# A change to a kernel

A Trainium2 kernel in raw Bass. Each change is traced through the code before it is run; then its result is given, and at the end why.

## The reference

~~~python
import numpy as np
import jax
import jax.numpy as jnp
def _softmax(x, axis=-1):
    return jax.nn.softmax(x, axis=axis)
def _gelu(x):
    return jax.nn.gelu(x, approximate=True)
def _silu(x):
    return jax.nn.silu(x)
def _sigmoid(x):
    return jax.nn.sigmoid(x)
def _layernorm(x, axis=-1, eps=1e-05):
    m = jnp.mean(x, axis=axis, keepdims=True)
    v = jnp.var(x, axis=axis, keepdims=True)
    return (x - m) / jnp.sqrt(v + eps)
def _scatter_add(tgt, idx, src, axis=0):
    return tgt.at[idx].add(src)
def _segment_sum(src, seg, n):
    return jax.ops.segment_sum(src, seg, n)
kernel_name = 'mk_metaformer_d1_conv_nchw384_r2_755444'
def setup_inputs(seed: int=0):
    np.random.seed(seed)
    _w = jnp.asarray
    def _rec_inputs():
        import jax
        import jax.numpy as jnp
        _gk = jax.random.key(seed)
        x = -0.0002221 + 1 * jax.random.normal(jax.random.fold_in(_gk, 1), (16, 192, 32, 32), jnp.float32)
        return x
    x = _rec_inputs()
    def _L0_conv_setup():
        import jax, jax.numpy as jnp
        import numpy as np
        STRIDE = 1
        PAD = 3
        def _dwconv(x, w, stride, pad):
            C = x.shape[1]
            return jax.lax.conv_general_dilated(x, w, window_strides=(stride, stride), padding=[(pad, pad), (pad, pad)], dimension_numbers=('NCHW', 'OIHW', 'NCHW'), feature_group_count=C)
        key = jax.random.key(seed)
        k1, k2 = jax.random.split(key)
        x = jax.random.normal(k1, (16, 192, 32, 32), dtype=jnp.float32)
        k_sz = 7
        fan_out = 1 * k_sz * k_sz
        std = np.sqrt(2.0 / fan_out).astype(np.float32)
        weight = jax.random.normal(k2, (192, 1, k_sz, k_sz), dtype=jnp.float32) * std
        return {'x': x, 'weight': weight}
    _L0_conv_all = _L0_conv_setup()
    _L0_conv_in = {k: v for k, v in _L0_conv_all.items() if k in ('weight',)}
    del _L0_conv_all
    def _L0_ffn_setup():
        import jax, jax.numpy as jnp
        import numpy as np
        NUM_GROUPS = 5
        EPS = 1e-05
        QB = 128.0
        def _binarize_weights_groupwise(W):
            n_out = W.shape[0]
            gs = n_out // NUM_GROUPS
            Wb = jnp.zeros_like(W)
            for g in range(NUM_GROUPS):
                wg = W[g * gs:(g + 1) * gs]
                z = wg - wg.mean()
                ste = z + jax.lax.stop_gradient(jnp.sign(z) - z)
                Wb = Wb.at[g * gs:(g + 1) * gs].set(ste)
            return Wb
        def _quantize_activations_groupwise(x):
            n = x.shape[0]
            gs = n // NUM_GROUPS
            xq = jnp.zeros_like(x)
            for g in range(NUM_GROUPS):
                ag = x[g * gs:(g + 1) * gs]
                gamma = jnp.max(jnp.abs(ag))
                xq = xq.at[g * gs:(g + 1) * gs].set(jnp.clip(ag * QB / (gamma + EPS), -QB + EPS, QB - EPS))
            return xq
        def _bitlinear(x, W, b):
            Wb = _binarize_weights_groupwise(W)
            y = jnp.einsum('btc,oc->bto', x, Wb) + b
            return _quantize_activations_groupwise(y)
        key = jax.random.key(seed)
        k1, k2, k3, k4, k5 = jax.random.split(key, 5)
        B, T, C = (10, 1024, 192)
        H = 4 * C
        lim1 = 1.0 / np.sqrt(C)
        lim2 = 1.0 / np.sqrt(H)
        x = jax.random.normal(k1, (B, T, C), dtype=jnp.float32)
        W1 = jax.random.uniform(k2, (H, C), minval=-lim1, maxval=lim1, dtype=jnp.float32)
        b1 = jax.random.uniform(k3, (H,), minval=-lim1, maxval=lim1, dtype=jnp.float32)
        W2 = jax.random.uniform(k4, (C, H), minval=-lim2, maxval=lim2, dtype=jnp.float32)
        b2 = jax.random.uniform(k5, (C,), minval=-lim2, maxval=lim2, dtype=jnp.float32)
        return {'x': x, 'W1': W1, 'b1': b1, 'W2': W2, 'b2': b2}
    _L0_ffn_all = _L0_ffn_setup()
    _L0_ffn_in = {k: v for k, v in _L0_ffn_all.items() if k in ('W1', 'b1', 'W2', 'b2')}
    del _L0_ffn_all
    return {'x': x, 'L0_conv_weight': _L0_conv_in['weight'], 'L0_ffn_W1': _L0_ffn_in['W1'], 'L0_ffn_b1': _L0_ffn_in['b1'], 'L0_ffn_W2': _L0_ffn_in['W2'], 'L0_ffn_b2': _L0_ffn_in['b2']}
def reference(x, L0_conv_weight, L0_ffn_W1, L0_ffn_b1, L0_ffn_W2, L0_ffn_b2):
    import jax
    import jax.numpy as jnp
    def _L0_conv_ref(x, weight):
        import jax, jax.numpy as jnp
        import numpy as np
        STRIDE = 1
        PAD = 3
        def _dwconv(x, w, stride, pad):
            C = x.shape[1]
            return jax.lax.conv_general_dilated(x, w, window_strides=(stride, stride), padding=[(pad, pad), (pad, pad)], dimension_numbers=('NCHW', 'OIHW', 'NCHW'), feature_group_count=C)
        w_sym = (weight + jnp.rot90(weight, k=1, axes=(2, 3)) + jnp.rot90(weight, k=2, axes=(2, 3)) + jnp.rot90(weight, k=3, axes=(2, 3))) * 0.25
        return _dwconv(x, w_sym, STRIDE, PAD)
    def _L0_ffn_ref(x, W1, b1, W2, b2):
        import jax, jax.numpy as jnp
        import numpy as np
        NUM_GROUPS = 5
        EPS = 1e-05
        QB = 128.0
        def _binarize_weights_groupwise(W):
            n_out = W.shape[0]
            gs = n_out // NUM_GROUPS
            Wb = jnp.zeros_like(W)
            for g in range(NUM_GROUPS):
                wg = W[g * gs:(g + 1) * gs]
                z = wg - wg.mean()
                ste = z + jax.lax.stop_gradient(jnp.sign(z) - z)
                Wb = Wb.at[g * gs:(g + 1) * gs].set(ste)
            return Wb
        def _quantize_activations_groupwise(x):
            n = x.shape[0]
            gs = n // NUM_GROUPS
            xq = jnp.zeros_like(x)
            for g in range(NUM_GROUPS):
                ag = x[g * gs:(g + 1) * gs]
                gamma = jnp.max(jnp.abs(ag))
                xq = xq.at[g * gs:(g + 1) * gs].set(jnp.clip(ag * QB / (gamma + EPS), -QB + EPS, QB - EPS))
            return xq
        def _bitlinear(x, W, b):
            Wb = _binarize_weights_groupwise(W)
            y = jnp.einsum('btc,oc->bto', x, Wb) + b
            return _quantize_activations_groupwise(y)
        h = _bitlinear(x, W1, b1)
        h = jax.nn.gelu(h, approximate=False)
        out = _bitlinear(h, W2, b2)
        return out
    def _gn(v, G=32, eps=1e-05):
        B_, C_, H_, W_ = v.shape
        g = v.reshape(B_, G, C_ // G, H_, W_)
        m = jnp.mean(g, axis=(2, 3, 4), keepdims=True)
        s = jnp.var(g, axis=(2, 3, 4), keepdims=True)
        return ((g - m) / jnp.sqrt(s + eps)).reshape(v.shape)
    def _ln_c(v, eps=1e-06):
        m = jnp.mean(v, axis=1, keepdims=True)
        s = jnp.var(v, axis=1, keepdims=True)
        return (v - m) / jnp.sqrt(s + eps)
    def _ln_t(v, eps=1e-05):
        m = jnp.mean(v, axis=-1, keepdims=True)
        s = jnp.var(v, axis=-1, keepdims=True)
        return (v - m) / jnp.sqrt(s + eps)
    def _to_tokens(v):
        B_, C_, H_, W_ = v.shape
        return v.reshape(B_, C_, H_ * W_).transpose(0, 2, 1)
    def _from_tokens(t, like):
        B_, C_, H_, W_ = like.shape
        return t.transpose(0, 2, 1).reshape(B_, C_, H_, W_)
    x = x + _L0_conv_ref(_ln_c(x), L0_conv_weight)
    t = _to_tokens(x)
    t = t + _L0_ffn_ref(_ln_t(t), L0_ffn_W1, L0_ffn_b1, L0_ffn_W2, L0_ffn_b2)
    x = _from_tokens(t, x)
    return x
_drawn_inputs = setup_inputs
def setup_inputs(seed=0):
    import zlib
    import numpy as np
    out = dict(_drawn_inputs(seed))
    spreads = {}
    factors = {'L0_ffn_b1': 8.0, 'L0_ffn_b2': 8.0}
    for name, (base, spread) in spreads.items():
        noise = np.random.default_rng([zlib.crc32(name.encode()), seed]).standard_normal(out[name].shape)
        drawn = base * np.exp(spread * noise) if base else spread * noise
        out[name] = jnp.asarray(drawn.astype(out[name].dtype))
    for name, factor in factors.items():
        out[name] = (out[name] * factor).astype(out[name].dtype)
    return out
~~~

## The kernel

This version passes the check below. Parts that the changes do not touch are left out, as marked.

~~~python
import concourse.bass as bass
from concourse import mybir
from contextlib import ExitStack
F32 = mybir.dt.float32
F16 = mybir.dt.float16
ALU = mybir.AluOpType
ACT = mybir.ActivationFunctionType
AX = mybir.AxisListType
RMAX = bass.bass_isa.ReduceOp.max
P = 128
B, C, H, W = 16, 192, 32, 32
PIX = H * W
HID = 4 * C
KS, PAD = 7, 3
GROUPS = 5
C1 = C - P
HALF = PIX // 2
QTR = HALF // 2
RB = 4
NB = H // RB
NN = B * NB
PAIRS = B // 2
SG = 16
NSG = C // SG
BLK = NN * SG
CG, CU = 4, 2
NCG, NCU = C // CG, C // CU
UW = 64
WW = 3 * CU * P
# ... lines 30 to 32 left out
MT = HID // P
MH = MT // 2
RP1 = HID // GROUPS // 3
RP2 = C // GROUPS
# ... lines 37 to 56 stand in the diff
    ctx = ExitStack()
    with ctx:
        arena = ctx.enter_context(nc.sbuf_tensor("arena", [P, ARENA], F32))
        def view(at, words, dt=F32):
            v = arena[:, at:at + words]
            return v if dt == F32 else v.bitcast(dt)
        def sb(name, shape, dt=F32):
            return ctx.enter_context(nc.sbuf_tensor(name, shape, dt))
        def sem(name):
            return ctx.enter_context(nc.semaphore(name))
        kz_d = nc.dram_tensor("kz_d", (RB, NCU, 3 * CU * UW * RB), F32).ap()
        park_d = nc.dram_tensor("park_d", (2 * (B - KEPT), P, RB * C), F32).ap()
        X1 = view(0, NN * C).rearrange("p (n c) -> p n c", n=NN)
        XB = NN * C
        XN = view(XB, C * NN).rearrange("p (c n) -> p c n", c=C)
# ... lines 72 to 84 stand in the diff
        w2w = view(at, GROUPS * HID).rearrange("p (g n) -> p g n", g=GROUPS)
        assert at + GROUPS * HID <= XB + 6 * BLK
# ... lines 87 to 115 stand in the diff
        wmean = sb("wmean", [P, 2 * GROUPS])
        am = sb("am", [P, GT])
        am2 = sb("am2", [P, GT])
        gm = sb("gm", [P, 10])
        bank = [ctx.enter_context(nc.psum_tensor(f"bank{i}", [P, 512], F32)) for i in range(8)]
# ... lines 121 to 127 stand in the diff
        tA, tB = bank[4], bank[5]
        xA, xB = bank[6], bank[7]
        consts = sem("consts"); zeroed = sem("zeroed"); ld_k = sem("ld_k"); ker_step = sem("ker_step")
# ... lines 131 to 137 stand in the diff
        conv = sem("conv"); cev = [sem(f"cev{i}") for i in range(2)]
# ... lines 139 to 149 stand in the diff
        st_o = [sem(f"st_o{i}") for i in range(Y2R)]; st_f15 = sem("st_f15")
        block = ctx.enter_context(nc.Block())
        def x1half(h, parked):
            return X1[:, RB * h:RB * h + RB, :] if parked is None or h < 2 * KEPT else parked
        def by_rows(o):
            return o.rearrange("p (r w) -> p w r", r=RB)[:, ::-1, :]
        def yslot(u):
# ... lines 157 to 162 stand in the diff
            return BUFS[:u + 1].count(BUFS[u])
        def user_before(u):
            return max((k for k in range(u) if BUFS[k] == BUFS[u]), default=-1)
        def mean1(k):
            return SM[:, 2 * NB * (k % 3):2 * NB * (k % 3 + 1)]
        def var1(k):
# ... lines 169 to 174 stand in the diff
        def taken(i):
            return batch_of(i) + 1
        @block.sync
        def _(sp):
            sp.dma_start(kraw, cw.rearrange("(p s) o a b -> p (s o) a b", s=2)).then_inc(ld_k, 16)
            def load_x(k):
                t = nat[k % 2]
                sp.dma_start(t[:, 0:2, :], x[2 * k:2 * k + 2, 0:P, :].rearrange("b c n -> c b n")).then_inc(ld_x[k % 2], 16)
                for e in range(2):
# ... lines 184 to 198 stand in the diff
                    dst = WB[BUFS[u]][r * W:(r + 1) * W, d0:d1, :, :].rearrange("p d c m -> p (d c) m")
                    sp.dma_start(dst, src).then_inc(ld_wb[BUFS[u]], 16)
            sp.wait_ge(st_ker, 16 * RB)
            sp.wait_ge(tr1, NB * PAIRS)
            for u in range(NCU):
                if u >= 4:
                    sp.wait_ge(conv, 8 if BUFS[u] >= 4 and user_before(u) < 0 else user_before(u) + 1)
                load_bands(u)
            for e in range(2):
                sp.wait_ge(cev[e], NCG // 2)
# ... lines 209 to 221 stand in the diff
                for e in range(2):
                    at = half * HALF + e * QTR
                    sp.dma_start(out[b, P:C, at:at + QTR], Y2[e * C1:(e + 1) * C1, slot, HALF:OW]).then_inc(done, 16)
# ... lines 225 to 246 stand in the diff
        @block.gpsimd
        def _(pool):
            def diagonal(m):
                pool.affine_select(out=m, in_=m, compare_op=ALU.not_equal, fill=1.0, base=0,
                                   pattern=[[-1, P]], channel_multiplier=1).then_inc(consts, 1)
# ... lines 252 to 260 stand in the diff
            pool.memset(ones, 1.0).then_inc(consts, 1)
            pool.tensor_scalar(perm.rearrange("p (w r) -> p r w", r=RB)[:, :, ::-1],
                               identf[:, :].rearrange("p (r w) -> p r w", r=RB), 1.0, None, ALU.mult).then_inc(consts, 1)
            def blanks(at, n, before):
# ... lines 265 to 273 left out
            blanks(XB, 2, 2)
            pool.wait_ge(blank, 4)
            for s in range(FT + LAGF):
                if 1 <= s <= FT and s % GT == 0:
# ... lines 278 to 283 stand in the diff
                    pool.partition_all_reduce(gm[:, 7:8], gm[:, 6:7], P, RMAX).then_inc(gall2, 1)
        @block.scalar
        def _(act):
            act.dma_start(b1s[:, :], b1.rearrange("(m p) -> p m", p=P), allow_slow_non_contiguous=True).then_inc(ld_b, 16)
            act.dma_start(b2s[:, 0:1], b2[0:P].rearrange("(p o) -> p o", o=1)).then_inc(ld_b, 16)
            for e in range(2):
                act.dma_start(b2s[e * C1:(e + 1) * C1, 1:2], b2[P:C].rearrange("(p o) -> p o", o=1)).then_inc(ld_b, 16)
            act.wait_ge(consts, 4)
            def bring(k):
# ... lines 293 to 300 stand in the diff
                    act.activation(X1[:, n:n + NB + 1:NB, :], bank[t % 8][:, 0:2 * C].rearrange("p (b c) -> p b c", b=2),
                                   ACT.Copy).then_inc(ev_x, 1)
            def deviation(k):
                act.wait_ge(var, k + 1)
                v = var1(k)
# ... lines 306 to 315 stand in the diff
                last.then_inc(xnA, 1)
            for k in range(PAIRS + 2):
                if k < PAIRS:
                    bring(k)
# ... lines 320 to 323 left out
            def conv_out(g):
                act.wait_ge(conv, 2 * (g + 1))
                dst, src = conv_out_parts(g)
# ... lines 327 to 348 left out
            def deviation2(k):
                a, z = BATCH[k]
                cols = slice(a * NB, z * NB)
                act.wait_ge(var, PAIRS + k + 1)
                act.activation(VR[:, cols], VR[:, cols], ACT.Sqrt, bias=eps[:, 1:2],
                               scale=1.0 / (C * XSC * XSC)).then_inc(sd, 1)
# ... lines 355 to 361 left out
            def hidden(s, m):
                c = s * MT + m
                act.wait_ge(mm1, c + 1)
                if m == 0:
# ... lines 366 to 372 stand in the diff
                               ACT.Identity, bias=b1s[:, m:m + 1], scale=1.0).then_inc(ev1, 1)
            def gelus(u, part):
# ... lines 375 to 380 stand in the diff
                elif u >= Y2R - 2:
                    act.wait_ge(st_f15, 48 * (u - Y2R + 3))
                act.wait_ge(mm2[0], u + 1)
                act.activation(Y2[:, u % Y2R, 0:HALF], m2a[:, :], ACT.Identity, bias=b2s[:, 0:1], scale=1.0).then_inc(ev2, 1)
                act.wait_ge(mm2[1], u + 1)
                act.activation(Y2[:, u % Y2R, HALF:OW], m2b[:, 0:QTR], ACT.Identity, bias=b2s[:, 1:2], scale=1.0).then_inc(ev2, 1)
            for s in range(-2, FT + LAGF):
# ... lines 388 to 394 stand in the diff
                    if 0 <= s < FT:
                        hidden(s, m)
                    if m == 1 and 0 <= s + 1 < FT:
# ... lines 398 to 409 stand in the diff
            dve.wait_ge(ld_k, 16)
            rev = slice(None, None, -1)
            def rot(s, k):
                w = kraw[:, s, :, :]
# ... lines 414 to 428 left out
            for s in range(2):
                for r in range(RB):
                    for d, (t0, t1) in enumerate(kz_rows(r)):
                        if t1 > t0:
                            a = r + KS - RB * d
# ... lines 434 to 439 stand in the diff
            def merge(kk, st, df, sm, vr):
                dve.wait_ge(bn, have(kk + 1))
                v.tensor_tensor(out=df, in0=st[:, :, 1], in1=st[:, :, 4], op=ALU.subtract).then_inc(mom, 1)
                v.tensor_tensor(out=sm, in0=st[:, :, 1], in1=st[:, :, 4], op=ALU.add).then_inc(mom, 1)
                v.tensor_tensor(out=vr, in0=st[:, :, 2], in1=st[:, :, 5], op=ALU.add).then_inc(mom, 1)
                dve.wait_ge(mom, 4 * kk + 3)
                v.tensor_tensor(out=df, in0=df, in1=df, op=ALU.mult).then_inc(mom, 1)
                dve.wait_ge(mom, 4 * kk + 4)
                v.scalar_tensor_tensor(out=vr, in0=df, scalar=float(C // 4), in1=vr, op0=ALU.mult, op1=ALU.add).then_inc(vsum, 1)
                v.tensor_scalar(sm, sm, -0.5, None, ALU.mult).then_inc(var, 1)
# ... lines 450 to 457 left out
            def normal1(k):
                mul, add = var1(k), mean1(k)
                dve.wait_ge(sd, k + 1)
                v.reciprocal(mul, mul).then_inc(rs, 1)
# ... lines 462 to 473 stand in the diff
                    stats1(k)
# ... lines 475 to 488 left out
            def weight_copies(part):
                dve.wait_ge(prep_t, part + 1)
                n = GROUPS * 3 * RP1
                if part == 0:
                    for dst in (W1A, W1M, W1Q):
                        v.memset(dst[:, n:], 0.0).then_inc(prep_done, 1)
                    for dst, src, ch in ((W1A, t1a, slice(0, P)), (W1Q, t1b, slice(0, P)), (W1M, t1a, slice(0, C1)),
                                         (W1M, t1b, slice(C1, P))):
                        o = dst[ch, 0:n].rearrange("p (g q r) -> p g r q", g=GROUPS, r=3)
                        i = src[ch, :].rearrange("p (g r q) -> p g r q", g=GROUPS, r=3)[:, :, :, 0:RP1]
                        v.tensor_copy(o, i).then_inc(prep_done, 1)
                else:
                    v.memset(W2T[:, :, GROUPS * RP2:], 0.0).then_inc(prep_done, 1)
# ... lines 502 to 525 stand in the diff
                dve.wait_ge(sd, PAIRS + k + 1)
                v.reciprocal(VR[:, cols], VR[:, cols]).then_inc(rs, 1)
                dve.wait_ge(rs, PAIRS + k + 1)
                v.tensor_tensor(out=SM[:, cols], in0=SM[:, cols], in1=VR[:, cols], op=ALU.mult).then_inc(nm, 1)
            def normal(h):
# ... lines 531 to 540 stand in the diff
                last.then_inc(tnv, 1)
            def token_low(h):
                t = TT[:, h % 2, :, :]
                dve.wait_ge(thi, 2 * h + 2)
# ... lines 545 to 550 stand in the diff
                if u % GT == GT - 1:
# ... lines 552 to 572 left out
            def final(u):
# ... lines 574 to 586 left out
                v.scalar_tensor_tensor(out=y[:, 0:HALF], in0=y[:, 0:HALF], scalar=-CLIP, in1=xA[:, :], op0=ALU.max, op1=ALU.add)
                v.scalar_tensor_tensor(out=y[:, HALF:OW], in0=y[:, HALF:OW], scalar=-CLIP, in1=xB[:, 0:QTR],
                                       op0=ALU.max, op1=ALU.add).then_inc(fin, 1)
# ... lines 590 to 610 stand in the diff
                    largest2(s - LAGE)
        @block.tensor
        def _(pe):
            t = nc.tensor
            pe.wait_ge(consts, 2)
            for k in range(PAIRS):
                pe.wait_ge(ld_x[k % 2], 48 * (k // 2 + 1))
                for j in range(NB):
# ... lines 619 to 622 left out
                    cols = slice(j * P, (j + 1) * P)
# ... lines 624 to 631 left out
            def conv_group(g):
                if g >= 4:
                    pe.wait_ge(cev[g % 2], (g - 4) // 2 + 1)
                dst, src = cps[g % 4], X1[:, :, g * CG:(g + 1) * CG]
                t.matmul(dst[:, :].rearrange("p (c n) -> p n c", c=CG), perm, src, start=True, stop=False)
                for c in range(CG):
# ... lines 638 to 644 left out
                    for db in (0, 1, -1):
                        lo, hi = max(0, -db), min(NB, NB - db)
                        last = t.matmul(ps[:, :, lo:hi], WB[BUFS[u]][:, 1 - db, e, :], xn[:, :, lo + db:hi + db],
# ... lines 648 to 650 left out
            for g in range(NCG):
# ... lines 652 to 655 left out
                if g == 43:
                    pe.wait_ge(prep_sign, GROUPS)
                    pe.wait_ge(prep_mean, 2)
                    for q in range(GROUPS):
                        for r in range(3):
                            c = (3 * q + r) * 64
# ... lines 662 to 673 stand in the diff
                    t.transpose(by_rows(xA[:, jj * P:(jj + 1) * P]), x1[:, jj, 0:P], identf[:, :])
                for jj in range(2):
                    t.transpose(by_rows(xB[:, jj * P:(jj + 1) * P]), x1[:, 2 + jj, C1:C], identf[:, :])
                for jj in range(2):
                    last = t.transpose(by_rows(xB[0:C1, jj * P:(jj + 1) * P]), x1[:, jj, P:C], identf[:, :])
                last.then_inc(xps, 1)
            def tokens(h):
# ... lines 681 to 683 left out
                for jj in range(RB):
                    last = t.transpose(by_rows(tA[:, jj * P:(jj + 1) * P]), TN[:, h % 2, jj, 0:P], identf[:, :])
                last.then_inc(trP, 1)
                for jj in range(RB):
                    last = t.transpose(by_rows(tB[:, jj * P:(jj + 1) * P]), TN[:, h % 2, jj, C1:C], identf[:, :])
# ... lines 689 to 699 left out
                t.matmul(o, W1Q[:, fs], TT[:, s % 2, 2, :], start=False, stop=True).then_inc(mm1, 1)
# ... lines 701 to 727 stand in the diff
                    pe.wait_ge(f15, 4)
                    if u:
# ... lines 730 to 739 stand in the diff
                    if 0 <= s < FT:
                        hidden(s, m)
                    if 0 <= u < FT:
# ... lines 743 to 760 left out
~~~

## The check

Each version is built for the chip and then run in the instruction-level simulator with its race detector on. The run must end, and the outputs must be finite and agree with the reference within bounds. A version can fail by a data race, a semaphore race, a deadlock, NaN or inf, wrong values, a read of memory that it has not written, or a refusal by the build. The simulator fills memory that was never written with NaN and refuses most reads of bytes that still belong to an earlier tile.

## Change 1, to the kernel above

~~~diff
--- before.py
+++ after.py
@@ -37,20 +37,22 @@
 FT = (B // GROUPS * GROUPS) * 2
 GT = FT // GROUPS
 OW = HALF + QTR
-WTN = 3 * HID // 2 + MT * C
+WTN = (3 * HID + MT * C) // 2
 PREP = 14
 ARENA = 52544
-YR, Y2R = 8, 8
+YR, Y2R = 9, 8
 YC = 3
-KEPT = 6
+KEPT = 4
 LAGA = GT
-LAG2 = LAGA + 1
+LAGH = LAGA + 1
+LAG2 = LAGH + 1
 LAGE = LAG2 + 1
 LAGF = LAGE + GT
-VBLK = 3
-BATCH = ((0, 1), (1, 3), (6, 8), (8, 10), (3, 6), (10, 12), (12, 15))
-BSTEP = (-2, -1, 0, 1, 2, 3, 4)
-FREED = {3: 3, 4: 4, 5: 6, 6: 7, 7: 7}
+MH = MT // 2
+VBLK = {k: (0, 1, 2, 3, 8, 9, 10) if k < PAIRS - 2 else tuple(range(9)) for k in range(PAIRS)}
+BATCH = ((0, 2), (2, 6), (6, 10), (10, 12), (12, 15))
+BSTEP = (-2, -1, 0, 1, 2)
+FREED = {3: 2, 4: 3, 5: 3, 6: 4, 7: 5, 8: 5}
 FIRST = 12
 BUFS = [u % 4 if u < FIRST else (4, 5, 0, 1, 2, 3)[(u - FIRST) % 6] for u in range(NCU)]
 def build(nc, x, cw, w1, b1, w2, b2, out):
@@ -72,13 +74,13 @@
         R = XB + C * NN
         PW = 3 * PIX
         nat = [view(at, PW).rearrange("p (s n) -> p s n", s=3) for at in (XB - 2 * NB * C, R)]
-        KZ = view(R - 6144, 6144)[0:C // 2].rearrange("p (r d s u t) -> p r d s u t", r=RB, d=3, s=2, u=UW)
+        KZ = view(5 * 2 * NB * C, 6144)[0:C // 2].rearrange("p (r d s u t) -> p r d s u t", r=RB, d=3, s=2, u=UW)
         wb_at = [R + i * WW for i in range(4)] + [XB, XB + WW]
         WB = [view(at, WW).rearrange("p (d c m) -> p d c m", d=3, c=CU) for at in wb_at]
-        at = XB + BLK
+        at = XB + 2 * WW
         WT = view(at, WTN)
         W1A, W1M, W1Q = [WT[:, i * HID // 2:(i + 1) * HID // 2].bitcast(F16) for i in range(3)]
-        W2T = WT[:, 3 * HID // 2:WTN].rearrange("p (m c) -> p m c", m=MT)
+        W2T = WT[:, 3 * HID // 2:WTN].bitcast(F16).rearrange("p (m c) -> p m c", m=MT)
         at += WTN
         w1w = view(at, GROUPS * 3 * C).rearrange("p (g n) -> p g n", g=GROUPS)
         at += GROUPS * 3 * C
@@ -87,29 +89,35 @@
         w1s = [w1w[:, g, 0:3 * C // 2].bitcast(F16).rearrange("p (r c) -> p r c", r=3) for g in range(GROUPS)]
         w2s = [w2w[:, g, 0:HID // 2].bitcast(F16).rearrange("p (m f) -> p m f", m=MT) for g in range(GROUPS)]
         TT = view(XB, 2 * 3 * HALF // 2, F16).rearrange("p (r k n) -> p r k n", r=2, k=3)
-        assert 3 * HALF <= BLK
-        at = XB + BLK + WTN
+        assert 3 * HALF <= 2 * WW
+        at = XB + 2 * WW + WTN
         TN = view(at, 2 * RB * C).rearrange("p (r j c) -> p r j c", r=2, j=RB)
         at += 2 * RB * C
         Y2 = view(at, Y2R * OW).rearrange("p (r n) -> p r n", r=Y2R)
+        ST2 = view(at, 4 * NB * 6).rearrange("p (n k) -> p n k", n=4 * NB)
+        DF2 = view(at + 4 * NB * 6, 4 * NB)
         at += Y2R * OW
-        X1L = [view(at + i * C * NB, C * NB).rearrange("p (n c) -> p n c", n=NB) for i in range(2)]
-        at += 2 * C * NB
-        X1F = [view(at + i * C * RB, C * RB).rearrange("p (n c) -> p n c", n=RB) for i in range(2)]
+        XL = [view(at + i * C * RB, C * RB).rearrange("p (n c) -> p n c", n=RB) for i in range(3)]
+        at += 3 * C * RB
+        XF = [view(at + i * C * RB, C * RB).rearrange("p (n c) -> p n c", n=RB) for i in range(2)]
         at += 2 * C * RB
+        HI = view(at, MT * HALF, F16).rearrange("p (r m n) -> p r m n", r=2, m=MT)
+        SA = view(at, NN * 6).rearrange("p (n k) -> p n k", n=NN)
+        assert at >= XB + 7 * BLK and at + NN * 6 <= XB + 8 * BLK
+        at += MT * HALF
         YB = at
         at = ARENA - 2 * P - P // 2
         assert YB + YC * MT * HALF <= at and R + PW <= at and R + 4 * WW <= at
         perm, ones, ident = view(at, P), view(at + P, P), view(at + 2 * P, P // 2, F16)
         KK = 2 * KS * KS
-        kraw, kacc = [view(7 * 2 * NB * C - (2 - k) * KK, KK)[0:C // 2].rearrange("p (s a b) -> p s a b", s=2, a=KS)
+        kraw, kacc = [view(5 * 2 * NB * C - (2 - k) * KK, KK)[0:C // 2].rearrange("p (s a b) -> p s a b", s=2, a=KS)
                       for k in range(2)]
         identf = sb("identf", [P, P])
         b1s = sb("b1s", [P, MT])
         b2s = sb("b2s", [P, 2])
         eps = sb("eps", [P, 2])
-        ST = sb("ST", [P, 3 * NB, 6])
-        DF = sb("DF", [P, 3 * NB])
+        ST = sb("ST", [P, 2 * NB, 6])
+        DF = sb("DF", [P, 2 * NB])
         SM = sb("SM", [P, NN])
         VR = sb("VR", [P, NN])
         wsum = sb("wsum", [P, 2 * GROUPS])
@@ -121,7 +129,7 @@
         cps = bank[0:4]
         t1a = bank[4][:, 0:480].bitcast(F16)
         t1b = bank[5][:, 0:480].bitcast(F16)
-        t2 = [bank[6 + m // 3][:, (m % 3) * 96:(m % 3) * 96 + 95].bitcast(F16).rearrange("p (g q) -> p g q", g=GROUPS)
+        t2 = [bank[2 + m // 3][:, (m % 3) * 96:(m % 3) * 96 + 95].bitcast(F16).rearrange("p (g q) -> p g q", g=GROUPS)
               for m in range(MT)]
         m1p = bank[0:2]
         m2a, m2b = bank[2], bank[3]
@@ -131,7 +139,7 @@
         st_ker = sem("st_ker")
         ld_x = [sem(f"ld_x{i}") for i in range(2)]
         tr1 = sem("tr1"); ev_x = sem("ev_x")
-        bn = sem("bn"); mom = sem("mom"); vsum = sem("vsum"); var = sem("var")
+        bn = sem("bn"); mom = sem("mom"); bnA = sem("bnA"); momA = sem("momA"); mix = sem("mix"); vsum = sem("vsum"); var = sem("var")
         sd = sem("sd"); rs = sem("rs"); nm = sem("nm")
         xnA = sem("xnA"); xnV = sem("xnV"); blank = sem("blank")
         ld_wb = [sem(f"ld_wb{i}") for i in range(6)]
@@ -139,11 +147,11 @@
         ld_w = sem("ld_w"); ld_b = sem("ld_b"); bias_step = sem("bias_step")
         prep_sum = sem("prep_sum"); prep_tot = sem("prep_tot"); prep_mean = sem("prep_mean")
         prep_sign = sem("prep_sign"); prep_t = sem("prep_t"); prep_done = sem("prep_done")
-        st_pk = sem("st_pk"); ld_l = [sem(f"ld_l{i}") for i in range(2)]; ld_f = [sem(f"ld_f{i}") for i in range(2)]
+        st_pk = [sem(f"st_pk{k}") for k in range(PAIRS)]; ld_l = [sem(f"ld_l{i}") for i in range(3)]; ld_f = [sem(f"ld_f{i}") for i in range(2)]
         tnv = sem("tnv"); trP = sem("trP"); trQ = sem("trQ"); thi = sem("thi"); tlo = sem("tlo")
         mm1 = sem("mm1"); ev1 = sem("ev1"); amx = sem("amx")
         gmx = sem("gmx"); gall = sem("gall"); gsc_t = sem("gsc_t"); gsc = sem("gsc")
-        gelu = sem("gelu")
+        gelu = sem("gelu"); hiA = sem("hiA"); hiV = sem("hiV"); lo2 = sem("lo2")
         mm2 = [sem("mm2a"), sem("mm2b")]; ev2 = sem("ev2"); amx2 = sem("amx2")
         gmx2 = sem("gmx2"); gall2 = sem("gall2"); gsc2_t = sem("gsc2_t"); gsc2 = sem("gsc2")
         xps = sem("xps"); clipd = sem("clipd"); fin = sem("fin"); f15 = sem("f15")
@@ -157,6 +165,11 @@
             r = u % YR
             at = YB + r * MT * HALF if r < YC else KEPT * NB * C + (r - YC) * MT * HALF
             return view(at, MT * HALF).rearrange("p (g n) -> p g n", n=QTR)
+        def low_half(u, m0, m1):
+            y = yslot(u)[:, 2 * m0:2 * m1, :].bitcast(F16)
+            return y.rearrange("p g (n e) -> p g n e", e=2)[:, :, :, 0]
+        def hib(u, m0, m1):
+            return HI[:, u % 2, m0:m1, :].rearrange("p m (h n) -> p (m h) n", n=QTR)
         def conv_out_parts(g):
             return X1[:, :, g * CG:(g + 1) * CG], cps[g % 4][:, :].rearrange("p (c n) -> p n c", c=CG)
         def uses(u):
@@ -169,6 +182,7 @@
             return VR[:, 2 * NB * (k % 3):2 * NB * (k % 3 + 1)]
         def kz_rows(r):
             return [(max(0, r + 1 - RB * d), min(RB, r + 1 + KS - RB * d)) for d in range(3)]
+        KZ_USED = [(1 if r == RB - 1 else 0, 2 if r == 0 else 3) for r in range(RB)]
         KER_STEPS = 7 + 2 * sum(z > a for r in range(RB) for a, z in kz_rows(r)) + 1
         def batch_of(i):
             return next(k for k, (a, z) in enumerate(BATCH) if a <= i < z)
@@ -184,15 +198,17 @@
                     sp.dma_start(t[e * C1:(e + 1) * C1, 2, :], x[2 * k + e, P:C, :]).then_inc(ld_x[k % 2], 16)
             load_x(0)
             load_x(1)
-            sp.wait_ge(ker_step, KER_STEPS)
-            for r in range(RB):
-                sp.dma_start(kz_d[r], KZ[:, r, :, :, :, :].rearrange("p d s u t -> p (d s u t)")).then_inc(st_ker, 16)
             for k in range(2, PAIRS):
                 sp.wait_ge(tr1, NB * (k - 1))
                 load_x(k)
+                if k == 3:
+                    sp.wait_ge(ker_step, KER_STEPS)
+                    for r, (d0, d1) in enumerate(KZ_USED):
+                        sp.dma_start(kz_d[r, :, d0 * CU * UW * RB:d1 * CU * UW * RB],
+                                     KZ[:, r, d0:d1, :, :, :].rearrange("p d s u t -> p (d s u t)")).then_inc(st_ker, 16)
             def load_bands(u):
                 for r in range(RB):
-                    d0, d1 = (1 if r == RB - 1 else 0), (2 if r == 0 else 3)
+                    d0, d1 = KZ_USED[r]
                     win = CU * UW * RB
                     src = bass.AP(kz_d.tensor, ((r * NCU + u) * 3 + d0) * win,
                                   [[RB, W], [UW * RB, CU * (d1 - d0)], [1, P]])
@@ -209,13 +225,11 @@
             for k in range(KEPT // 2, PAIRS):
                 a = 4 * (k - KEPT // 2)
                 sp.dma_start(park_d[a:a + 4].rearrange("h p m -> p h m"), X1[:, 2 * NB * k:2 * NB * (k + 1), :]
-                             .rearrange("p (h n) c -> p h (n c)", h=4)).then_inc(st_pk, 16)
-            def bring(i):
-                h = 2 * (i - KEPT)
-                sp.dma_start(X1L[i % 2].rearrange("p (h n) c -> p h (n c)", h=2),
-                             park_d[h:h + 2].rearrange("h p m -> p h m")).then_inc(ld_l[i % 2], 16)
-            def bring_half(h):
-                sp.dma_start(X1F[h % 2].rearrange("p n c -> p (n c)"), park_d[h - 2 * KEPT]).then_inc(ld_f[h % 2], 16)
+                             .rearrange("p (h n) c -> p h (n c)", h=4)).then_inc(st_pk[k], 16)
+            def bring_on(h):
+                sp.dma_start(XL[h % 3].rearrange("p n c -> p (n c)"), park_d[h - 2 * KEPT]).then_inc(ld_l[h % 3], 16)
+            def bring_back(h):
+                sp.dma_start(XF[h % 2].rearrange("p n c -> p (n c)"), park_d[h - 2 * KEPT]).then_inc(ld_f[h % 2], 16)
             def store(u, slot, done):
                 b, half = u // 2, u % 2
                 sp.dma_start(out[b, 0:P, half * HALF:(half + 1) * HALF], Y2[:, slot, 0:HALF]).then_inc(done, 16)
@@ -225,22 +239,24 @@
             for h in range(2):
                 sp.wait_ge(f15, 2 * (h + 1))
                 store(FT + h, Y2R - 2 + h, st_f15)
-            sp.wait_ge(st_pk, 16 * (PAIRS - KEPT // 2))
-            bring(KEPT)
-            bring(KEPT + 1)
-            bring_half(2 * KEPT)
-            bring_half(2 * KEPT + 1)
+            sp.wait_ge(st_pk[KEPT // 2], 16)
+            for h in range(2 * KEPT, 2 * KEPT + 3):
+                bring_on(h)
+            bring_back(2 * KEPT)
+            bring_back(2 * KEPT + 1)
+            for k in range(KEPT // 2 + 1, PAIRS):
+                sp.wait_ge(st_pk[k], 16)
             for s in range(FT + LAGF + 2):
-                i = KEPT + 2 + (s - 2 * KEPT) // 2
-                if s >= 2 * KEPT and s % 2 == 0 and i < B - 1:
-                    sp.wait_ge(tnv, 2 * (i - 2) + 2)
-                    bring(i)
+                h = s + 1
+                if 2 * KEPT + 3 <= h < FT:
+                    sp.wait_ge(tnv, h - 2)
+                    bring_on(h)
                 u = s - LAGF - 1
                 if 0 <= u < FT:
                     sp.wait_ge(fin, u + 1)
                     store(u, u % Y2R, st_o[u % Y2R])
                     if 2 * KEPT <= u < FT - 2:
-                        bring_half(u + 2)
+                        bring_back(u + 2)
             for r in range(Y2R):
                 sp.wait_ge(st_o[r], 48 * len(range(r, FT, Y2R)))
             sp.wait_ge(st_f15, 96)
@@ -252,9 +268,9 @@
             pool.memset(identf[:, :], 0.0).then_inc(consts, 1)
             pool.wait_ge(consts, 1)
             diagonal(identf[:, :])
-            pool.memset(view(R - 6144, 6144), 0.0).then_inc(zeroed, 1)
             pool.memset(eps[:, 0:1], 1e-6).then_inc(consts, 1)
             pool.memset(eps[:, 1:2], 1e-5 / (XSC * XSC)).then_inc(consts, 1)
+            pool.memset(view(5 * 2 * NB * C, 6144), 0.0).then_inc(zeroed, 1)
             pool.memset(ident, 0.0).then_inc(consts, 1)
             pool.wait_ge(consts, 5)
             diagonal(ident)
@@ -278,6 +294,12 @@
                     g = s // GT - 1
                     pool.wait_ge(gmx, g + 1)
                     pool.partition_all_reduce(gm[:, 1:2], gm[:, 0:1], P, RMAX).then_inc(gall, 1)
+                u = s - LAGH
+                if 0 <= u < FT:
+                    for e, done in enumerate((hiA, hiV)):
+                        pool.wait_ge(done, u + 1)
+                        pool.tensor_tensor(out=low_half(u, e * MH, (e + 1) * MH), in0=yslot(u)[:, e * MT:(e + 1) * MT, :],
+                                           in1=hib(u, e * MH, (e + 1) * MH), op=ALU.subtract).then_inc(lo2, 1)
                 u = s - LAGE
                 if 0 <= u < FT and u % GT == GT - 1:
                     pool.wait_ge(gmx2, u // GT + 1)
@@ -293,8 +315,10 @@
                 for j in range(NB):
                     t = NB * k + j
                     act.wait_ge(tr1, t + 1)
-                    if t == NB * (PAIRS - 2):
+                    if t == NB * 4:
                         act.wait_ge(ker_step, KER_STEPS)
+                    if t == NB * 5:
+                        act.wait_ge(st_ker, 16 * RB)
                     if t == NB * (PAIRS - 1):
                         act.wait_ge(tr1, NB * (PAIRS - 1))
                     n = 2 * NB * k + j
@@ -306,10 +330,8 @@
                 act.activation(v, v, ACT.Sqrt, bias=eps[:, 0:1], scale=1.0 / C).then_inc(sd, 1)
             def normal1(k):
                 act.wait_ge(nm, k + 1)
-                if k == 0:
-                    act.wait_ge(st_ker, 16 * RB)
                 for n in range(2 * NB):
-                    if n % NB >= VBLK:
+                    if n not in VBLK[k]:
                         b = 2 * NB * k + n
                         last = act.activation(XN[:, :, b], X1[:, b, :], ACT.Identity, bias=mean1(k)[:, n:n + 1],
                                               scale=var1(k)[:, n:n + 1])
@@ -366,7 +388,7 @@
                     if s >= YR:
                         act.wait_ge(mm2[1], s - YR + 1)
                     elif s >= YC:
-                        act.wait_ge(st_pk, 16 * (PAIRS - KEPT // 2))
+                        act.wait_ge(st_pk[KEPT // 2 + s - YC], 16)
                         act.wait_ge(f15, 4)
                         act.wait_ge(var, PAIRS + FREED[s])
                 act.activation(yslot(s)[:, 2 * m:2 * m + 2, :], m1p[c % 2][:, :].rearrange("p (h n) -> p h n", h=2),
@@ -375,6 +397,11 @@
                 act.wait_ge(gsc, u // GT + 1)
                 y = yslot(u)[:, 4 * part:4 * part + 4, :]
                 act.activation(y, y, ACT.Gelu, scale=gm[:, 5:6]).then_inc(gelu, 1)
+            def high(u):
+                act.wait_ge(gelu, 3 * (u + 1))
+                if u >= 2:
+                    act.wait_ge(mm2[1], u - 1)
+                act.activation(hib(u, 0, MH), yslot(u)[:, 0:MT, :], ACT.Copy).then_inc(hiA, 1)
             def result(u):
                 if u >= Y2R:
                     act.wait_ge(st_o[u % Y2R], 48 * (u // Y2R))
@@ -388,7 +415,11 @@
                 if s == -2:
                     x_alone(0)
                     x_alone(1)
+                if s == -2:
+                    deviation2(0)
                 u, first = s - LAGA, (s - LAGA) % GT == 0
+                if 0 <= s - LAGH < FT:
+                    high(s - LAGH)
                 if 0 <= s - LAGE < FT:
                     result(s - LAGE)
                 for m in range(MT):
@@ -398,12 +429,12 @@
                         token_high(s + 1)
                     if m % 2 and 0 <= u < FT and not first:
                         gelus(u, m // 2)
+                    for k in range(1, len(BATCH)):
+                        if BSTEP[k] + 1 == s and m == 3:
+                            deviation2(k)
                 if 0 <= u < FT and first:
                     for part in range(3):
                         gelus(u, part)
-                for k in range(len(BATCH)):
-                    if BSTEP[k] == s:
-                        deviation2(k)
         @block.vector
         def _(dve):
             v = nc.vector
@@ -434,6 +465,7 @@
                             rows = kacc[:, s, a - t1 + 1:a - t0 + 1, :].rearrange("p a b -> p b a")
                             v.tensor_copy(KZ[:, r, d, s, W - 1 - PAD:W + PAD, t0:t1], rows[:, :, rev]).then_inc(ker_step, 1)
             v.memset(wsum[:, :], 0.0).then_inc(ker_step, 1)
+            MIX = 15
             def have(kk):
                 k = max(0, kk - PAIRS)
                 return min(kk, PAIRS) * 2 * NB + sum(q - p for p, q in BATCH[:k]) * NB
@@ -462,12 +494,9 @@
                 dve.wait_ge(rs, k + 1)
                 v.tensor_tensor(out=add, in0=add, in1=mul, op=ALU.mult).then_inc(nm, 1)
                 dve.wait_ge(nm, k + 1)
-                if k == 0:
-                    dve.wait_ge(st_ker, 16 * RB)
-                for n in range(2 * NB):
-                    if n % NB < VBLK:
-                        b = 2 * NB * k + n
-                        last = v.tensor_scalar(XN[:, :, b], X1[:, b, :], mul[:, n:n + 1], add[:, n:n + 1], ALU.mult, ALU.add)
+                for n in VBLK[k]:
+                    b = 2 * NB * k + n
+                    last = v.tensor_scalar(XN[:, :, b], X1[:, b, :], mul[:, n:n + 1], add[:, n:n + 1], ALU.mult, ALU.add)
                 last.then_inc(xnV, 1)
             for k in range(PAIRS + 1):
                 if k < PAIRS:
@@ -502,24 +531,63 @@
                     for m in range(MT):
                         v.tensor_copy(W2T[:, m, 0:GROUPS * RP2].rearrange("p (g q) -> p g q", g=GROUPS),
                                       t2[m]).then_inc(prep_done, 1)
+            def lower_statistics(a, z):
+                for n in range(a, z):
+                    v.bn_stats(SA[:, n, :], X1[:, n, 0:P]).then_inc(bnA, 1)
+            per = NN // 8
             for g in range(NCG):
                 if g % 2:
                     dve.wait_ge(conv, 2 * (g + 1))
                     dst, src = conv_out_parts(g)
                     v.tensor_copy(dst, src).then_inc(cev[1], 1)
+                if g == 32:
+                    for e in range(2):
+                        dve.wait_ge(cev[e], P // CG // 2)
+                if 32 <= g < 48 and g % 2:
+                    lower_statistics((g - 32) // 2 * per, ((g - 32) // 2 + 1) * per)
                 if g == 33:
                     weight_sums()
                 if g == 37:
                     weight_means()
                 if g == 45:
                     weight_copies(0)
-            weight_copies(1)
             def statistics(k):
                 a, z = BATCH[k]
                 for n in range(a * NB, z * NB):
-                    v.bn_stats(ST[:, n - a * NB, :], X1[:, n, :]).then_inc(bn, 1)
-                cols, m = slice(a * NB, z * NB), (z - a) * NB
-                merge(PAIRS + k, ST[:, 0:m, :], DF[:, 0:m], SM[:, cols], VR[:, cols])
+                    v.bn_stats(ST2[:, n - a * NB, :], X1[:, n, P:C]).then_inc(bn, 1)
+                n0, n1, m = a * NB, z * NB, (z - a) * NB
+                sa, sb_, sm, vr, df = SA[:, n0:n1, :], ST2[:, 0:m, :], SM[:, n0:n1], VR[:, n0:n1], DF2[:, 0:m]
+                at = MIX * k
+                if k == 0:
+                    dve.wait_ge(bnA, NN)
+                dve.wait_ge(bn, have(PAIRS + k + 1))
+                v.tensor_tensor(out=sa[:, :, 0], in0=sa[:, :, 1], in1=sa[:, :, 4], op=ALU.add).then_inc(mix, 1)
+                v.tensor_tensor(out=sb_[:, :, 0], in0=sb_[:, :, 1], in1=sb_[:, :, 4], op=ALU.add).then_inc(mix, 1)
+                v.tensor_tensor(out=sa[:, :, 3], in0=sa[:, :, 1], in1=sa[:, :, 4], op=ALU.subtract).then_inc(mix, 1)
+                v.tensor_tensor(out=sb_[:, :, 3], in0=sb_[:, :, 1], in1=sb_[:, :, 4], op=ALU.subtract).then_inc(mix, 1)
+                v.tensor_tensor(out=vr, in0=sa[:, :, 2], in1=sa[:, :, 5], op=ALU.add).then_inc(mix, 1)
+                v.tensor_tensor(out=df, in0=sb_[:, :, 2], in1=sb_[:, :, 5], op=ALU.add).then_inc(mix, 1)
+                dve.wait_ge(mix, at + 4)
+                v.tensor_tensor(out=sa[:, :, 3], in0=sa[:, :, 3], in1=sa[:, :, 3], op=ALU.mult).then_inc(mix, 1)
+                v.tensor_tensor(out=sb_[:, :, 3], in0=sb_[:, :, 3], in1=sb_[:, :, 3], op=ALU.mult).then_inc(mix, 1)
+                v.tensor_tensor(out=sa[:, :, 1], in0=sa[:, :, 0], in1=sb_[:, :, 0], op=ALU.subtract).then_inc(mix, 1)
+                v.scalar_tensor_tensor(out=sm, in0=sa[:, :, 0], scalar=2.0, in1=sb_[:, :, 0], op0=ALU.mult,
+                                       op1=ALU.add).then_inc(mix, 1)
+                dve.wait_ge(mix, at + 7)
+                v.scalar_tensor_tensor(out=vr, in0=sa[:, :, 3], scalar=float(P // 4), in1=vr, op0=ALU.mult,
+                                       op1=ALU.add).then_inc(mix, 1)
+                dve.wait_ge(mix, at + 8)
+                v.scalar_tensor_tensor(out=df, in0=sb_[:, :, 3], scalar=float(C1 // 4), in1=df, op0=ALU.mult,
+                                       op1=ALU.add).then_inc(mix, 1)
+                dve.wait_ge(mix, at + 9)
+                v.tensor_tensor(out=sa[:, :, 1], in0=sa[:, :, 1], in1=sa[:, :, 1], op=ALU.mult).then_inc(mix, 1)
+                dve.wait_ge(mix, at + 10)
+                v.tensor_scalar(sm, sm, -1.0 / 6.0, None, ALU.mult).then_inc(mix, 1)
+                dve.wait_ge(mix, at + 12)
+                v.tensor_tensor(out=vr, in0=vr, in1=df, op=ALU.add).then_inc(mix, 1)
+                dve.wait_ge(mix, at + 15)
+                v.scalar_tensor_tensor(out=vr, in0=sa[:, :, 1], scalar=P * C1 / (4 * C), in1=vr, op0=ALU.mult,
+                                       op1=ALU.add).then_inc(var, 1)
             def scales(k):
                 a, z = BATCH[k]
                 cols = slice(a * NB, z * NB)
@@ -531,10 +599,10 @@
                 i, half = h // 2, h % 2
                 dve.wait_ge(nm, PAIRS + taken(i))
                 if i >= KEPT:
-                    dve.wait_ge(ld_l[i % 2], 16 * ((i - KEPT) // 2 + 1))
+                    dve.wait_ge(ld_l[h % 3], 16 * ((h - 2 * KEPT) // 3 + 1))
                 if h >= 2:
                     dve.wait_ge(trQ, h - 1)
-                x1 = x1half(h, X1L[i % 2][:, half * RB:(half + 1) * RB, :])
+                x1 = x1half(h, XL[h % 3])
                 for jj in range(RB):
                     n = RB * h + jj
                     last = v.tensor_scalar(TN[:, h % 2, jj, :], x1[:, jj, :], VR[:, n:n + 1], SM[:, n:n + 1], ALU.mult, ALU.add)
@@ -545,6 +613,11 @@
                 v.tensor_tensor(out=t[:, 2, :], in0=tB[:, :], in1=t[:, 1, :], op=ALU.subtract).then_inc(tlo, 1)
                 dve.wait_ge(tlo, 2 * h + 1)
                 v.tensor_tensor(out=t[0:C1, 1, :], in0=tA[0:C1, :], in1=t[0:C1, 0, :], op=ALU.subtract).then_inc(tlo, 1)
+            def high(u):
+                dve.wait_ge(gelu, 3 * (u + 1))
+                if u >= 2:
+                    dve.wait_ge(mm2[1], u - 1)
+                v.tensor_copy(hib(u, MH, MT), yslot(u)[:, MT:2 * MT, :]).then_inc(hiV, 1)
             def largest(u):
                 dve.wait_ge(ev1, MT * (u + 1))
                 v.tensor_reduce(am[:, u % GT:u % GT + 1], yslot(u), AX.XY, ALU.max, apply_absolute_value=True).then_inc(amx, 1)
@@ -590,21 +663,25 @@
             for e in range(2):
                 dve.wait_ge(cev[e], NCG // 2)
             for s in range(-2, FT + LAGF):
+                for k in range(1, len(BATCH)):
+                    if BSTEP[k] + 2 == s:
+                        scales(k)
+                if 0 <= s + 1 < FT:
+                    token_low(s + 1)
+                if 0 <= s - LAGH < FT:
+                    high(s - LAGH)
+                if s >= -1 and s + 2 < FT:
+                    normal(s + 2)
                 if 1 <= s <= FT:
                     largest(s - 1)
-                if 0 <= s + 1 < FT:
-                    token_low(s + 1)
-                for k in range(len(BATCH)):
-                    if BSTEP[k] + 1 == s and k:
-                        scales(k)
-                if s >= -1 and s + 2 < FT:
-                    normal(s + 2)
                 for k in range(len(BATCH)):
                     if BSTEP[k] == s:
                         statistics(k)
                 if s == -2:
                     scales(0)
                     normal(0)
+                if s == -1:
+                    weight_copies(1)
                 if 0 <= s - LAGF < FT:
                     final(s - LAGF)
                 if 0 <= s - LAGE < FT:
@@ -662,12 +739,6 @@
                             t.transpose(t1a[:, c:c + RP1], w1s[q][0:RP1, r, 0:P], ident[0:RP1, 0:RP1])
                             last = t.transpose(t1b[:, c:c + RP1], w1s[q][0:RP1, r, C1:C], ident[0:RP1, 0:RP1])
                     last.then_inc(prep_t, 1)
-                if g == 45:
-                    pe.wait_ge(prep_sign, 2 * GROUPS)
-                    for m in range(MT):
-                        for q in range(GROUPS):
-                            last = t.transpose(t2[m][:, q, :], w2s[q][0:RP2, m, :], ident[0:RP2, 0:RP2])
-                    last.then_inc(prep_t, 1)
             def x_back(h, parked):
                 x1 = x1half(h, parked)
                 for jj in range(RB):
@@ -701,27 +772,33 @@
             def lower(u, m):
                 if m == 0 and u >= 1:
                     pe.wait_ge(ev2, 2 * u)
-                if m % 2 == 0:
-                    pe.wait_ge(gelu, 3 * u + m // 2 + 1)
-                last = t.matmul(m2a[:, :], W2T[:, m, 0:P], yslot(u)[:, 2 * m:2 * m + 2, :].rearrange("p e n -> p (e n)"),
-                                start=(m == 0), stop=(m == MT - 1))
+                if m % MH == 0:
+                    pe.wait_ge(lo2, 2 * u + m // MH + 1)
+                o = m2a[:, :].rearrange("p (h n) -> p h n", h=2)
+                for n, src in enumerate((hib(u, m, m + 1), low_half(u, m, m + 1))):
+                    last = t.matmul(o, W2T[:, m, 0:P], src, start=(m == n == 0), stop=(m == MT - 1 and n == 1))
                 if m == MT - 1:
                     last.then_inc(mm2[0], 1)
             def upper(u):
                 for m in range(MT):
-                    for e in range(2):
-                        last = t.matmul(m2b[e * C1:(e + 1) * C1, 0:QTR], W2T[:, m, P:C], yslot(u)[:, 2 * m + e, :],
-                                        start=(m == 0), stop=(m == MT - 1))
+                    for n, src in enumerate((hib(u, m, m + 1), low_half(u, m, m + 1))):
+                        for e in range(2):
+                            last = t.matmul(m2b[e * C1:(e + 1) * C1, 0:QTR], W2T[:, m, P:C], src[:, e, :],
+                                            start=(m == n == 0), stop=(m == MT - 1 and n == 1))
                 last.then_inc(mm2[1], 1)
             for e in range(2):
                 pe.wait_ge(cev[e], NCG // 2)
-            pe.wait_ge(prep_done, PREP)
             for s in range(-2, FT + LAGF):
                 if s == -2:
                     for half in range(2):
                         if half:
                             pe.wait_ge(f15, 2)
                         x_back(FT + half, None)
+                    pe.wait_ge(prep_sign, 2 * GROUPS)
+                    for m in range(MT):
+                        for q in range(GROUPS):
+                            last = t.transpose(t2[m][:, q, :], w2s[q][0:RP2, m, :], ident[0:RP2, 0:RP2])
+                    last.then_inc(prep_t, 1)
                     continue
                 u = s - LAGF
                 if 0 <= u < FT:
@@ -730,10 +807,11 @@
                         pe.wait_ge(fin, u)
                     if u >= 2 * KEPT:
                         pe.wait_ge(ld_f[u % 2], 16 * ((u - 2 * KEPT) // 2 + 1))
-                    x_back(u, X1F[u % 2])
+                    x_back(u, XF[u % 2])
                 if 0 <= s + 1 < FT:
                     tokens(s + 1)
                 if s == 0:
+                    pe.wait_ge(prep_done, PREP)
                     pe.wait_ge(bias_step, 1)
                 u = s - LAG2
                 for m in range(MT):
~~~

### Trace

1. Hunks in order.
 - Constants: `WTN` 1728, `YR` 9, `KEPT` 4, lag `LAGH`, `VBLK`, `BATCH`, `FREED`.
 - Layout: `KZ`/`kraw` move to word 15360; `WT` to `XB + 2 * WW`; `W2T` becomes F16; new `ST2`, `DF2`, `XL`, `XF`, `HI`, `SA`.
 - PSUM: `t2` moves from banks 6/7 to 2/3.
 - Semaphores: `bnA`, `mix`, `hiA`, `hiV`, `lo2`; `st_pk` and `ld_l` become lists.
 - Helpers `low_half`, `hib`, `KZ_USED`.
 - SP: later kernel store, per-half parking loads.
 - Pool: later zeroing, a subtract into `low_half`.
 - ACT: new waits, `high`, earlier `deviation2`.
 - DVE: split statistics, `high`, reordered loop, `weight_copies(1)` at s == -1.
 - PE: the W2 transposes leave g == 45 for s == -2; the second product takes high and low parts; `prep_done` is waited for at s == 0.

2. Early SBUF. `KZ` occupies 15360..21504, which is X1 of pairs 5 and 6; `nat[0]` starts at 24576-3072 = 21504, so they only touch. `kraw`/`kacc` end at 15360, inside pair 4. ACT waits `ker_step` at t = 32 and `st_ker` at t = 40, before X1 of pairs 4 and 5 is written. Partial stores follow `KZ_USED`, and `load_bands` reads the same d0:d1; its largest in-window offset is 31*4+127 = 251 < 256. This closes.

3. Late layout, in words past XB. TT 0..1536, WT 1536..3264, w1w 3264..6144, w2w 6144..9984. On reuse: TN 3264..4800, Y2 4800..10944 (ST2/DF2 in its first 224), XL to 13248, XF to 14784, HI to 17856, YB after it. YB + 9216 is 27072, absolute 51648 <= 52224. SA is 14784..15552, inside XN block 7 (14336..16384), and DVE waits `cev[e]` >= 16, meaning 32 groups or 128 channels are done. The bounds hold.

4. Two overlays deserve lifetimes. TN and ST2 cover w1w, whose w1s transposes finish at g == 43, before the final `cev` waits. Y2 covers all of w2w, and w2s is now read later than before. w2s[q] takes the first 384 words of its 768: w2s[4] is 6144+3072 = 9216 to 9600. Y2 slot 6 is 4800 + 6*768 = 9408 to 10176. So slot 6 covers words 9408..9600 of w2s[4], F16 elements 384..767, which are m = 3, 4, 5. Is slot 6 written before the transposes read those?

5. The old code transposed at g == 45, ahead of every `x_back`, so any later write to slot 6 followed the reads. The new PE order at s == -2 is: `x_back(FT + 0, None)` with `last.then_inc(xps, 1)`; `pe.wait_ge(f15, 2)`; `x_back(FT + 1, None)`; then `pe.wait_ge(prep_sign, 2 * GROUPS)` and `t.transpose(t2[m][:, q, :], w2s[q][0:RP2, m, :], ...)`. ACT starts s == -2 with `x_alone(0)`, `x_alone(1)`. Their bodies are left out, but SP fixes where they put the data: `sp.wait_ge(f15, 2 * (h + 1))` and then `store(FT + h, Y2R - 2 + h, st_f15)`, which for h = 0 stores `Y2[:, 6, 0:HALF]` and the columns HALF:OW. Therefore f15 >= 2 says that slot 6 holds image 15's first half, on all 128 partitions, with partitions 0..37 and words 0..191 of the slot included.

6. PE passes that same f15 >= 2 before it transposes, so the overwrite comes first on every schedule. It is ordered (write, `f15`, PE read), so this pair is not a race. Could something restore w2s? `prep_sign` is only a count of sign results; PE's last `cev` waits end the convolution, and no printed line rewrites w2s after that. Where the signs are issued is left out; placed with the weight preparation of the convolution loop, as the g == 43 wait on `prep_sign` suggests, they precede `x_alone` on ACT, and PE's `cev` waits followed by `xps` order them with the write. The bytes read are then X1 data.

7. What the transpose gives: the words are fp32 values of x plus the convolution, read as F16 halves. A high half has an ordinary exponent field (around 01111 or 10000), so it is finite. A low half holds the low 16 mantissa bits of an accumulated fp32 value, close to uniform, so about 1 in 32 has the F16 exponent all ones, nearly always NaN. With 38 partitions by 192 words there are 7296 low halves, some 228 of them NaN or Inf. Whether the transpose passes bits or multiplies by the identity, NaN reaches t2[3..5] for q = 4.

8. `weight_copies(1)` copies t2 into F16 `W2T`, channels 152..189. `lower` and `upper` multiply those columns for every token: a NaN weight gives NaN for the output channel's sum, stored later through `result`. So the second product already contains NaN.

9. Remaining places. t2 in banks 2/3: PE waits both final `cev`, so the convolution's evictions are done, and m2a/m2b first run at s = 8, after `prep_done` at s = 0. Closed.

10. `statistics`: 6+4+1+1+1+1+1 = 15 increments equals `MIX`. The mean is -(2A+B)/6 with A, B sums of two half-means, equal to -(128 mA + 64 mB)/192; the last factor 128*64/(4*192) suits A-B. Each wait names the step it needs: at+7 and at+8 the squares, at+9 the difference, at+12 both partial variances, at+15 the rest.

11. Slots 3..8 start at 6144, end 6144+6*3072 = 24576 = XB. Slot 3 covers images 4 and 5: `st_pk[2]`, and `FREED` 2 means batches up to image 5. Slot 8 covers images 14, 15: `st_pk[7]`, batch 4, and f15 = 4. Closed.

12. Pool's `low_half` writes the first F16 of each fp32 word it reads, element by element. `hiA` and `hiV` order `hib` before it, `lo2` orders PE after it, and `mm2[1]` >= u-1 guards HI's two slots. All operands are in SBUF, as the Trainium skill's PSUM page demands of GpSimd.

13. Weighing: no wait cycle was met in the traced hand-offs; `x_alone(0)` needs only `xps`, which precedes PE's f15 wait. The certain fault is step 6: W2's last sign group is overwritten by image 15 before its moved transpose. Reading raw mantissa halves as F16 makes NaN appear rather than merely wrong finite numbers. Finite wrong values are second, and a reported race on the reused words third. The forecast is NaN, first in t2 and W2T, then in output channels 152..189.

Verdict before the run: it produces NaN or inf (chance of passing: 4 in 100).

### Result

The version produced NaN or inf.

~~~text
NonfiniteError: bank3 has 87 nan elements, 0.35773026315789475%
~~~

## Why change 1 failed

Another version passed the same check. Against the failing version:

~~~diff
--- before.py
+++ after.py
@@ -790,15 +790,15 @@
                 pe.wait_ge(cev[e], NCG // 2)
             for s in range(-2, FT + LAGF):
                 if s == -2:
-                    for half in range(2):
-                        if half:
-                            pe.wait_ge(f15, 2)
-                        x_back(FT + half, None)
                     pe.wait_ge(prep_sign, 2 * GROUPS)
                     for m in range(MT):
                         for q in range(GROUPS):
                             last = t.transpose(t2[m][:, q, :], w2s[q][0:RP2, m, :], ident[0:RP2, 0:RP2])
                     last.then_inc(prep_t, 1)
+                    for half in range(2):
+                        if half:
+                            pe.wait_ge(f15, 2)
+                        x_back(FT + half, None)
                     continue
                 u = s - LAGF
                 if 0 <= u < FT:
~~~

The deciding rule comes from the code. `Y2` is laid over `w2w`, so a `w2s` read must precede the first write of the `Y2` words above it. From `XB`, `w2s[4]` occupies 9216..9600 and `Y2` slot 6 occupies 9408..10176. They share F16 elements 384..767, that is m = 3, 4, 5.

The failing PE stream runs `x_back(FT + half, None)` for both halves with `pe.wait_ge(f15, 2)` between them, and only then transposes `w2s`. SP stores slot `Y2R - 2 + h` on that same `f15`, so image 15's fp32 values already fill slot 6. Read as F16, their low halves hold near-random bits, and about 1 in 32 is NaN or Inf.

The message fits: 87 is 0.35773% of 24320 = 128 × 190, one `t2[m]`. For q = 4 one m has 4864 elements, 2432 of them low halves, so about 76 are expected. Which m it was is not named.

The repair issues the transposes before the first `x_back`. `xps` then follows them, and the Trainium skill's TensorE page says matmuls complete in program order. This cures the fault, provided `x_alone`, whose body is left out, waits on `xps`. Before the change, the transposes at `g == 45` protected it. A chip would be harmed too: the wait order itself puts the overwrite first.

The trace in hindsight. Steps 4 to 7 decided it: the overlap at 9408..9600, the `f15` wait ahead of the transposes, and the low halves read as F16. Recounted, 38 × 192 = 7296 low halves and about 228 specials over three chunks agree with 87 in one chunk.

Two steps hold a false detail, and neither changes the verdict. Step 8 says that `lower` multiplies columns 152..189; `lower` takes `W2T[:, m, 0:P]`, columns 0..127, so only `upper`, with `W2T[:, m, P:C]`, reads them. Step 1 says that `ld_l` becomes a list; it was already a list of two semaphores and grows to three.

Step 6 rested on left-out lines for where the signs are issued, and steps 5 and 13 for the body of `x_alone`. The result settles that the overwritten words reach `bank3` and that the run gets as far as these transposes without hanging. The trace named no second fault. The pass of the repaired version supports the closures of steps 2, 3 and 9 to 12 in the simulator only.

To carry over. When a change moves a read of a buffer later on its engine, compute in words which later tiles overlay that buffer. Then check whether a wait now ahead of the read already implies that one of those tiles was written.
